# Fake-quantised product, mixture of experts, cross-attention, routed low-rank layer

A Trainium2 kernel in Tile, and a series of changes to it. Each change is traced through the code, then its result is given.

The kernel keeps four 128-token tiles `xs[t]` in SBUF and updates them in turn with a quantised product, a two-level top-2 mixture of experts and grouped cross-attention over 32 (group, tile) units; a 64-key routed low-rank layer is added to them on the way to `out`. TensorE writes into eight PSUM banks split over `psa` (four), `psb` (two) and `psq` (two); VectorE and ScalarE empty them, GpSimd does small arithmetic and indirect loads, and DMAs move 32-row blocks to finish transposes. The attention loop is pipelined by hand: a trip issues the scores of unit i + 2, the value product of unit i, the queries of unit i + 5 where there is one, and the output projection of unit i. Tracked dependences and tile slots order the engines, and `keep_in_program_order` additionally fixes the order of the loop's matmuls.

## The inputs

The reference program's inputs, by name, type and shape:

~~~text
x: float32 [2, 256, 512]
ctx_4096: float32 [2, 512, 512]
mask_1x1xSxS2_ff0: float32 [1, 1, 256, 512]
L0_xattn_x1_scale: float32 [1]
L0_xattn_x1_zp: float32 [1]
L0_xattn_x2_scale: float32 [1]
L0_xattn_x2_zp: float32 [1]
L0_ffn_router_w: float32 [512, 16]
L0_ffn_router_b: float32 [16]
L0_ffn_router_bias: float32 [16]
L0_ffn_ew1: float32 [16, 512, 128]
L0_ffn_eb1: float32 [16, 128]
L0_ffn_ew2: float32 [16, 512, 128]
L0_ffn_eb2: float32 [16, 128]
L0_ffn_ew3: float32 [16, 128, 512]
L0_ffn_eb3: float32 [16, 512]
L0_ffn_sw1: float32 [512, 256]
L0_ffn_sb1: float32 [256]
L0_ffn_sw2: float32 [512, 256]
L0_ffn_sb2: float32 [256]
L0_ffn_sw3: float32 [256, 512]
L0_ffn_sb3: float32 [512]
L1_xattn_q_proj_w: float32 [4096, 512]
L1_xattn_k_proj_w: float32 [1024, 512]
L1_xattn_v_proj_w: float32 [1024, 512]
L1_xattn_o_proj_w: float32 [512, 4096]
L1_xattn_q_norm_w: float32 [128]
L1_xattn_k_norm_w: float32 [128]
L1_ffn_A_w: float32 [512, 512]
L1_ffn_B_w: float32 [512, 512]
L1_ffn_Wq_w: float32 [16, 512]
L1_ffn_keys: float32 [64, 16]
~~~

## The kernel

This version passes the check below.

~~~python
from contextlib import ExitStack
import concourse.bass as bass
import concourse.tile as tile
from concourse import mybir
from concourse.masks import make_identity
from concourse._compat import with_exitstack
FP = mybir.dt.float32
BF = mybir.dt.bfloat16
I32 = mybir.dt.int32
AF = mybir.ActivationFunctionType
ALU = mybir.AluOpType
AX = mybir.AxisListType
P = 128
D = 512
KC = D // P
B, S, S2 = 2, 256, 512
NQ = P // 32
T = B * S
NT = T // P
M = B * S2 // P
NE, G, GE = 16, 4, 4
NX = NE + 2
NKV, REP, HD = 8, 4, 128
NL = 64
RANK = D // NL
RD = 16
LN_EPS = 1e-5
RMS_EPS = 1e-5
MAGIC = 12582912.0
BIG = 3.0e38
C_B1, C_B2, C_QN, C_KN = 0, NX, 2 * NX, 2 * NX + 1
@with_exitstack
def tile_fq_moe_xattn_lora(
    ctx: ExitStack,
    tc: tile.TileContext,
    x: bass.AP,
    cx: bass.AP,
    cxT: bass.AP,
    mask: bass.AP,
    fq: bass.AP,
    rw: bass.AP,
    rb: bass.AP,
    cols: bass.AP,
    wexp: bass.AP,
    b3: bass.AP,
    wkv: bass.AP,
    wqo: bass.AP,
    wab: bass.AP,
    wr: bass.AP,
    keysT: bass.AP,
    out: bass.AP,
):
    nc = tc.nc
    const = ctx.enter_context(tc.tile_pool(name="const", bufs=1))
    keep = ctx.enter_context(tc.tile_pool(name="keep", bufs=1))
    wring = ctx.enter_context(tc.tile_pool(name="wring", bufs=4))
    small = ctx.enter_context(tc.tile_pool(name="small", bufs=4))
    xwork = ctx.enter_context(tc.tile_pool(name="xwork", bufs=2))
    psa = ctx.enter_context(tc.tile_pool(name="psa", bufs=4, space=bass.MemoryType.PSUM))
    psb = ctx.enter_context(tc.tile_pool(name="psb", bufs=2, space=bass.MemoryType.PSUM))
    psq = ctx.enter_context(tc.tile_pool(name="psq", bufs=2, space=bass.MemoryType.PSUM))
    turns = [psb, psq]
    def bank_a(name):
        return psa.tile([P, 512], FP, tag="a", name=name)
    def bank_b(name):
        turns.append(turns.pop(0))
        return turns[-1].tile([P, 512], FP, tag="b", name=name)
    def weights(src, name):
        n = src.shape[1]
        t = wring.tile([P, 4, 512], FP, tag="w", name=name)
        nc.sync.dma_start(t[:, :n, :], src)
        return t
    ident = const.tile([P, P], FP, name="ident")
    make_identity(nc, ident)
    identb = const.tile([P, P], BF, name="identb")
    nc.gpsimd.tensor_copy(identb, ident)
    nhalf = const.tile([P, REP], FP, name="nhalf")
    nc.gpsimd.memset(nhalf, -0.5)
    fqs = const.tile([P, 4], FP, name="fqs")
    nc.scalar.dma_start(fqs, fq.partition_broadcast(P))
    onesb = const.tile([P, P], BF, name="onesb")
    nc.gpsimd.memset(onesb, 1.0)
    enum = const.tile([P, NE], FP, name="enum")
    nc.gpsimd.iota(
        enum, pattern=[[1, NE]], base=0, channel_multiplier=0, allow_small_or_imprecise_dtypes=True
    )
    pidx = const.tile([P, 1], FP, name="pidx")
    nc.gpsimd.iota(
        pidx, pattern=[[1, 1]], base=0, channel_multiplier=1, allow_small_or_imprecise_dtypes=True
    )
    colv = const.tile([P, 2 * NX + 2], FP, name="colv")
    nc.gpsimd.dma_start(colv, cols)
    qkn = const.tile([P, 1], FP, name="qkn")
    nc.gpsimd.tensor_tensor(
        qkn, colv[:, C_QN : C_QN + 1], colv[:, C_KN : C_KN + 1], ALU.mult
    )
    moe = ctx.enter_context(ExitStack())
    rtp = moe.enter_context(tc.tile_pool(name="rtp", bufs=1))
    mwork = moe.enter_context(tc.tile_pool(name="mwork", bufs=3))
    wpick = moe.enter_context(tc.tile_pool(name="wpick", bufs=2))
    sb3 = rtp.tile([P, D], FP, name="sb3")
    nc.gpsimd.dma_start(sb3, b3[NE : NE + 1, :].rearrange("a d -> (a d)").partition_broadcast(P))
    early = moe.enter_context(ExitStack())
    cbig = early.enter_context(tc.tile_pool(name="cbig", bufs=1))
    ework = early.enter_context(tc.tile_pool(name="ework", bufs=2))
    cwork = early.enter_context(tc.tile_pool(name="cwork", bufs=3))
    qwork = early.enter_context(tc.tile_pool(name="qwork", bufs=4))
    cT = cbig.tile([P, B, KC, S2], FP, tag="cT", name="cT")
    wk0 = wring.tile([P, KC, 512], FP, tag="w", name="wk0")
    xs = []
    for kc in range(KC):
        nc.sync.dma_start(cT[:, 0, kc, :], cxT[:, 0, kc, :])
        nc.scalar.dma_start(wk0[:, kc, :], wkv[0][:, kc, :])
        t = kc
        xt = keep.tile([P, D], FP, tag=f"x{t}", name=f"x{t}")
        nc.sync.dma_start(xt, x[t * P : (t + 1) * P, :])
        xs.append(xt)
    nc.sync.dma_start(cT[:, 1], cxT[:, 1])
    cts = []
    for m in range(M):
        ct = cwork.tile([P, D], FP, tag="ct", name=f"ct{m}")
        nc.sync.dma_start(ct, cx[m * P : (m + 1) * P, :])
        cts.append(ct)
    xnT = keep.tile([P, KC, T], FP, tag="xnT", name="xnT")
    kT = keep.tile([P, NQ, B, 2, KC, 4, 32], FP, tag="kT", name="kT")
    vv = keep.tile([P, M, NKV * HD], FP, tag="vv", name="vv")
    maskt = keep.tile([P, S // P, S2], FP, tag="mask", name="maskt")
    rfq = const.tile([P, 4], FP, name="rfq")
    nc.vector.reciprocal(rfq, fqs)
    def inv_sqrt(dst, src):
        n = src.shape[1]
        nc.gpsimd.tensor_tensor(dst, src, nhalf[:, :n], ALU.pow)
    def layernorm(dst, src):
        st = small.tile([P, nc.vector.BN_STATS_DIM], FP, tag="st", name="st")
        nc.vector.bn_stats(st, src)
        mv = small.tile([P, nc.vector.BN_AGGR_DIM], FP, tag="mv", name="mv")
        nc.vector.bn_aggr(mv, st)
        ve = small.tile([P, 1], FP, tag="ve", name="ve")
        nc.vector.tensor_scalar_add(ve, mv[:, 1:2], LN_EPS)
        rs = small.tile([P, 1], FP, tag="rs", name="rs")
        inv_sqrt(rs, ve)
        nc.vector.tensor_scalar(dst, src, mv[:, 0:1], rs, ALU.subtract, ALU.mult)
    def quantised(dst, src):
        nc.vector.tensor_scalar(src, src, 0.0, 255.0, ALU.max, ALU.min)
        nc.vector.tensor_scalar(dst, src, MAGIC, MAGIC + 128.0, ALU.add, ALU.subtract)
    def transposed(dst, src, name):
        pt = bank_b(name)
        n = dst.shape[1]
        for c in range(n):
            nc.tensor.transpose(pt[:, c * P : (c + 1) * P], src[:, c * P : (c + 1) * P], ident)
        nc.scalar.copy(dst, pt[:, : n * P].rearrange("p (c q) -> p c q", q=P))
    def context_product(c, w, m, name, bank=None):
        st = m % (S2 // P)
        ps = (bank or bank_a)(name)
        for kc in range(KC):
            nc.tensor.matmul(
                ps, lhsT=c[:, kc, st * P : (st + 1) * P], rhs=w[:, kc, :],
                start=(kc == 0), stop=(kc == KC - 1),
            )
        return ps
    def blocks_turned(z, src):
        nc.vector.transpose(z, src)
    def moved(engines, dst, z):
        for r in range(NQ):
            for a in range(NQ):
                w = (a + r) % NQ
                engines[a % len(engines)].dma_start(
                    dst[w * 32 : (w + 1) * 32, a], z[a * 32 : (a + 1) * 32, w]
                )
    xn_of = {}
    def normed(li, t):
        xn_of[t] = xwork.tile([P, D], FP, tag="xn", name=f"xn{li}_{t}")
        layernorm(xn_of[t], xs[t])
    def turned(li, t):
        transposed(xnT[:, :, t * P : (t + 1) * P], xn_of.pop(t), f"pxn{li}_{t}")
    def normed_and_transposed(li):
        for t in range(NT):
            normed(li, t)
            turned(li, t)
    fqd = const.tile([P, 8], FP, name="fqd")
    dd1, dd2, s12, s12d1, s12d2, call = (fqd[:, j : j + 1] for j in range(6))
    z_of = fqs.rearrange("p (k two) -> p k two", two=2)[:, :, 1]
    nc.gpsimd.tensor_scalar(fqd[:, 0:2], z_of, -1.0, 128.0, ALU.mult, ALU.add)
    nc.gpsimd.tensor_tensor(s12, fqs[:, 0:1], fqs[:, 2:3], ALU.mult)
    nc.gpsimd.tensor_scalar(fqd[:, 3:5], fqd[:, 0:2], s12, None, ALU.mult)
    nc.gpsimd.tensor_scalar(call, dd1, s12d2, float(D), ALU.mult, ALU.mult)
    zk = [
        vv[:, b * KC : (b + 1) * KC, 512:].rearrange("p w (m h j) -> p w m h j", m=KC, h=4)
        for b in range(B)
    ]
    def key_norm(hf, m, pk):
        sq = ework.tile([P, 4, HD], FP, tag="sq", name=f"ksq{hf}_{m}")
        nc.scalar.activation(sq, pk.rearrange("p (h d) -> p h d", d=HD), AF.Square)
        ss = small.tile([P, 4], FP, tag="kss", name=f"kss{hf}_{m}")
        nc.vector.tensor_reduce(ss, sq, AX.X, ALU.add)
        nc.vector.tensor_scalar(ss, ss, 1.0 / HD, RMS_EPS, ALU.mult, ALU.add)
        rk = small.tile([P, 4], FP, tag="krs", name=f"krs{hf}_{m}")
        inv_sqrt(rk, ss)
        kn = ework.tile([P, 4, HD], FP, tag="kn", name=f"kn{hf}_{m}")
        nc.vector.tensor_tensor(
            kn, pk.rearrange("p (h d) -> p h d", d=HD),
            rk.unsqueeze(2).to_broadcast([P, 4, HD]), ALU.mult,
        )
        b, mb = divmod(m, KC)
        blocks_turned(zk[b][:, :, mb].rearrange("p w h j -> p h w j"), kn.rearrange("p h d -> p (h d)"))
        if mb == KC - 1:
            dst = kT[:, :, b, hf].rearrange("p a m h j -> p a (m h j)")
            moved([nc.sync], dst, zk[b].rearrange("p w m h j -> p w (m h j)"))
            nc.scalar.mul(dst, dst, qkn)
    first = [bank_a(f"pk0_{m}") for m in range(M // B)]
    for kc in range(KC):
        for m, pk in enumerate(first):
            nc.tensor.matmul(
                pk, lhsT=cT[:, 0, kc, m * P : (m + 1) * P], rhs=wk0[:, kc, :],
                start=(kc == 0), stop=(kc == KC - 1),
            )
    q1T = cbig.tile([P, KC, T], BF, tag="q1T", name="q1T")
    rowq = const.tile([P, NT], FP, name="rowq")
    q1s = []
    for t in range(NT):
        xn = xwork.tile([P, D], FP, tag="xn", name=f"xn0_{t}")
        layernorm(xn, xs[t])
        nc.vector.tensor_scalar(xn, xn, rfq[:, 0:1], fqs[:, 1:2], ALU.mult, ALU.add)
        q1 = qwork.tile([P, D], BF, tag="q1", name=f"q1_{t}")
        quantised(q1, xn)
        junk = cbig.tile([P, D], BF, tag="junk", name=f"qjunk{t}")
        nc.scalar.activation(junk, q1, AF.Copy, accum_out=rowq[:, t : t + 1])
        q1s.append(q1)
    second = [context_product(cT[:, 1], wk0, m, f"pk0_{m}", bank_b) for m in (4, 5)]
    for m, pk in enumerate(first):
        key_norm(0, m, pk)
    for tt in range(NT // 2):
        pt = turns[0].tile([P, 2, D], BF, tag="b", name=f"pxq{tt}")
        turns.append(turns.pop(0))
        for k in range(2):
            for c in range(KC):
                nc.tensor.transpose(
                    pt[:, k, c * P : (c + 1) * P], q1s[2 * tt + k][:, c * P : (c + 1) * P], identb
                )
        nc.scalar.copy(
            q1T[:, :, 2 * tt * P : (2 * tt + 2) * P].rearrange("p c (k q) -> p k c q", k=2),
            pt.rearrange("p k (c q) -> p k c q", q=P),
        )
    for m, pk in zip((4, 5), second):
        key_norm(0, m, pk)
    cq = cbig.tile([P, M, D], BF, tag="cq", name="cq")
    shift = const.tile([P, 1], FP, name="shift")
    nc.gpsimd.memset(shift, -(MAGIC + 128.0))
    rowc = const.tile([P, NT], FP, name="rowc")
    nc.vector.tensor_scalar(rowc, rowq, s12d2, call, ALU.mult, ALU.add)
    for b in range(B):
        for m in range(b * KC, (b + 1) * KC):
            ct = cts[m]
            nc.scalar.activation(ct, ct, AF.Relu, scale=rfq[:, 2:3], bias=fqs[:, 3:4])
            nc.vector.tensor_scalar(ct, ct, 255.0, MAGIC, ALU.min, ALU.add)
            nc.scalar.activation(cq[:, m, :], ct, AF.Identity, bias=shift)
        m = 6 + b
        key_norm(0, m, context_product(cT[:, 1], wk0, m, f"pk0_{m}"))
        pcol = bank_b(f"pcol{b}")
        for kc in range(KC):
            nc.tensor.matmul(
                pcol, lhsT=onesb, rhs=cq[:, b * KC + kc, :],
                start=(kc == 0), stop=(kc == KC - 1),
            )
        colc = xwork.tile([P, D], FP, tag="xn", name=f"colc{b}")
        nc.scalar.mul(colc, pcol, s12d1)
        for t in range(b * NT // B, (b + 1) * NT // B):
            nc.vector.scalar_tensor_tensor(
                xs[t], xs[t], rowc[:, t : t + 1], colc, ALU.add, ALU.add
            )
            po = bank_b(f"pfq{t}")
            for kc in range(KC):
                nc.tensor.matmul(
                    po, lhsT=q1T[:, kc, t * P : (t + 1) * P], rhs=cq[:, b * KC + kc, :],
                    start=(kc == 0), stop=(kc == KC - 1),
                )
            nc.vector.scalar_tensor_tensor(xs[t], po, s12, xs[t], ALU.mult, ALU.add)
    rws = const.tile([P, KC, NE], FP, name="rws")
    nc.sync.dma_start(rws, rw)
    rbs = const.tile([P, 2 * NE], FP, name="rbs")
    nc.sync.dma_start(rbs, rb.partition_broadcast(P))
    nc.sync.dma_start(maskt, mask.rearrange("(a p) s -> p a s", p=P))
    wrs = const.tile([P, KC, RD], FP, name="wrs")
    nc.sync.dma_start(wrs, wr)
    keyss = const.tile([RD, NL], FP, name="keyss")
    nc.sync.dma_start(keyss, keysT)
    before = rtp.tile([P, NE, NE], FP, name="before")
    nc.gpsimd.memset(before, 1.0)
    nc.gpsimd.affine_select(
        out=before, in_=before, compare_op=ALU.is_ge, fill=0.0,
        base=-1, pattern=[[1, NE], [-1, NE]], channel_multiplier=0,
    )
    normed_and_transposed(1)
    sc = rtp.tile([P, NT, NE], FP, name="sc")
    for t in range(NT):
        pl = bank_b(f"plog{t}")
        for kc in range(KC):
            nc.tensor.matmul(
                pl[:, :NE], lhsT=xnT[:, kc, t * P : (t + 1) * P], rhs=rws[:, kc, :],
                start=(kc == 0), stop=(kc == KC - 1),
            )
        lg = small.tile([P, NE], FP, tag="lg", name=f"lg{t}")
        nc.vector.tensor_add(lg, pl[:, :NE], rbs[:, :NE])
        nm = small.tile([P, 1], FP, tag="lnm", name=f"lnm{t}")
        nc.vector.tensor_reduce(nm, lg, AX.X, ALU.max, negate=True)
        sm = small.tile([P, 1], FP, tag="lsm", name=f"lsm{t}")
        nc.scalar.activation(lg, lg, AF.Exp, bias=nm, accum_out=sm)
        rs = small.tile([P, 1], FP, tag="lrs", name=f"lrs{t}")
        nc.vector.reciprocal(rs, sm)
        nc.vector.scalar_tensor_tensor(sc[:, t, :], lg, rs, rbs[:, NE:], ALU.mult, ALU.add)
    def ranks(vals, n, name):
        k = vals.shape[1]
        other = vals.unsqueeze(2).to_broadcast([P, k, n, n])
        own = vals.unsqueeze(3).to_broadcast([P, k, n, n])
        gt = rtp.tile([P, k, n, n], FP, tag="gt", name=f"gt{name}")
        eq = rtp.tile([P, k, n, n], FP, tag="eq", name=f"eq{name}")
        nc.vector.tensor_tensor(gt, other, own, ALU.is_gt)
        nc.vector.tensor_tensor(eq, other, own, ALU.is_equal)
        nc.vector.tensor_tensor(
            eq, eq, before[:, :n, :n].unsqueeze(1).to_broadcast([P, k, n, n]), ALU.mult
        )
        nc.vector.tensor_add(gt, gt, eq)
        rk = rtp.tile([P, k, n], FP, name=f"rank{name}")
        nc.vector.tensor_reduce(rk, gt, AX.X, ALU.add)
        return rk
    sc_g = sc.rearrange("p t (g k) -> p (t g) k", k=GE)
    gm = rtp.tile([P, NT, G], FP, name="gm")
    nc.vector.tensor_reduce(gm.rearrange("p t g -> p (t g)"), sc_g, AX.X, ALU.max)
    grank = ranks(gm, G, "g").rearrange("p t g -> p (t g)")
    gkeep = rtp.tile([P, NT * G], FP, name="gkeep")
    nc.vector.tensor_scalar(gkeep, grank, 2.0, None, ALU.is_lt)
    goff = rtp.tile([P, NT * G], FP, name="goff")
    nc.vector.tensor_scalar(goff, gkeep, BIG, BIG, ALU.mult, ALU.subtract)
    mk = rtp.tile([P, NT, NE], FP, name="mk")
    mk_g = mk.rearrange("p t (g k) -> p (t g) k", k=GE)
    nc.vector.tensor_tensor(
        mk_g, sc_g, gkeep.unsqueeze(2).to_broadcast([P, NT * G, GE]), ALU.mult
    )
    nc.vector.tensor_tensor(
        mk_g, mk_g, goff.unsqueeze(2).to_broadcast([P, NT * G, GE]), ALU.add
    )
    erank = ranks(mk, NE, "e")
    gate = rtp.tile([P, NT, NE], FP, name="gate")
    nc.vector.scalar_tensor_tensor(gate, erank, 2.0, sc, ALU.is_lt, ALU.mult)
    sel = rtp.tile([P, NT, NE], BF, name="sel")
    nc.vector.tensor_scalar(sel, erank, 2.0, None, ALU.is_lt)
    pcnt = bank_b("pcnt")
    nc.tensor.matmul(
        pcnt[:, : NT * NE], lhsT=onesb, rhs=sel.rearrange("p t e -> p (t e)"),
        start=True, stop=True,
    )
    cnt = rtp.tile([P, NE], FP, name="cnt")
    nc.vector.tensor_reduce(
        cnt, pcnt[:, : NT * NE].rearrange("p (t e) -> p e t", e=NE), AX.X, ALU.add
    )
    act = rtp.tile([P, 1, NE], FP, name="act")
    nc.vector.tensor_scalar(act[:, 0, :], cnt, 0.5, None, ALU.is_gt)
    arank = ranks(act, NE, "a")
    nactf = rtp.tile([P, 1], FP, name="nactf")
    nc.vector.tensor_reduce(nactf, act[:, 0, :], AX.X, ALU.add)
    nacti = rtp.tile([P, 1], I32, name="nacti")
    nc.vector.tensor_copy(nacti, nactf)
    def picked(pool, r, name):
        def looked_up(table, tag):
            junk = pool.tile([P, NE], FP, tag="junk", name=f"junk{tag}{name}")
            o = pool.tile([P, 1], FP, tag=tag, name=f"{tag}{name}")
            nc.vector.scalar_tensor_tensor(
                junk, arank[:, 0, :], r, table, ALU.is_equal, ALU.mult, accum_out=o
            )
            return o
        ef = looked_up(enum, "ef")
        ri = pool.tile([P, 2], I32, tag="ri", name=f"ri{name}")
        nc.vector.tensor_scalar(ri[:, 0:1], ef, float(P), pidx, ALU.mult, ALU.add)
        nc.vector.tensor_copy(ri[:, 1:2], ef)
        w = pool.tile([P, 3 * D], FP, tag="wd", name=f"wd{name}")
        nc.gpsimd.indirect_dma_start(
            out=w, out_offset=None, in_=wexp.rearrange("e p j d -> (e p) (j d)"),
            in_offset=bass.IndirectOffsetOnAxis(ap=ri[:, 0:1], axis=0),
        )
        bb = pool.tile([P, D], FP, tag="bb", name=f"bb{name}")
        nc.gpsimd.indirect_dma_start(
            out=bb, out_offset=None, in_=b3,
            in_offset=bass.IndirectOffsetOnAxis(ap=ri[:, 1:2], axis=0),
        )
        b1 = looked_up(colv[:, C_B1 : C_B1 + NE], "b1")
        b2 = looked_up(colv[:, C_B2 : C_B2 + NE], "b2")
        gs = [looked_up(gate[:, t, :], f"g{t}") for t in range(NT)]
        return w.rearrange("p (j d) -> p j d", d=D), bb, b1, b2, gs
    static = [picked(wpick, float(r), f"r{r}") for r in range(2)]
    for t in range(NT):
        nc.vector.tensor_add(xs[t], xs[t], sb3)
        for r in range(2):
            nc.vector.scalar_tensor_tensor(
                xs[t], static[r][1], static[r][4][t], xs[t], ALU.mult, ALU.add
            )
    w = weights(wkv[1], "wk1")
    for m in range(M):
        key_norm(1, m, context_product(cT[:, m * P // S2], w, m, f"pk1_{m}"))
    w = weights(wkv[2], "wv0")
    for m in range(M):
        pv = context_product(cT[:, m * P // S2], w, m, f"pv0_{m}")
        nc.scalar.copy(vv[:, m, :512], pv)
    early.close()
    def hidden(w, b1, b2, name):
        hs = []
        for j in range(2):
            ph = bank_b(f"ph{name}_{j}")
            for kc in range(KC):
                nc.tensor.matmul(
                    ph, lhsT=w[:, j, kc * P : (kc + 1) * P], rhs=xnT[:, kc, :],
                    start=(kc == 0), stop=(kc == KC - 1),
                )
            hs.append(ph)
        a = xwork.tile([P, T], FP, tag="xn", name=f"a{name}")
        nc.scalar.activation(a, hs[0], AF.Silu, bias=b1)
        h = mwork.tile([P, T], FP, tag="h", name=f"h{name}")
        nc.vector.scalar_tensor_tensor(h, hs[1], b2, a, ALU.add, ALU.mult)
        return h
    def put_out(ys, h, w3, start, stop):
        for t in range(NT):
            nc.tensor.matmul(
                ys[t], lhsT=h[:, t * P : (t + 1) * P], rhs=w3, start=start, stop=stop
            )
    def add_gated(ys, gs):
        for t in range(NT):
            nc.vector.scalar_tensor_tensor(xs[t], ys[t], gs[t], xs[t], ALU.mult, ALU.add)
    shared = []
    for j in range(2):
        e = NE + j
        w = weights(wexp[e], f"we{e}")
        shared.append((
            hidden(w, colv[:, C_B1 + e : C_B1 + e + 1], colv[:, C_B2 + e : C_B2 + e + 1], f"s{j}"),
            w,
        ))
    h0 = hidden(static[0][0], static[0][2], static[0][3], "r0")
    ys = [bank_a(f"ysh{t}") for t in range(NT)]
    for j, (h, w) in enumerate(shared):
        put_out(ys, h, w[:, 2, :], j == 0, j == 1)
    for t in range(NT):
        nc.vector.tensor_add(xs[t], xs[t], ys[t])
    h1 = hidden(static[1][0], static[1][2], static[1][3], "r1")
    for r, h in enumerate((h0, h1)):
        ys = [bank_a(f"yr{r}_{t}") for t in range(NT)]
        put_out(ys, h, static[r][0][:, 2, :], True, True)
        add_gated(ys, static[r][4])
    wv1 = weights(wkv[3], "wv1")
    cT1 = [weights(cxT[:, b], f"cT1_{b}") for b in range(B)]
    wqs, wos = {0: weights(wqo[0, 0], "wq0")}, {}
    nact = nc.values_load(nacti[0:1, 0:1], min_val=2, max_val=NE)
    with tc.If(nact > 2):
        with ExitStack() as more:
            mpool = more.enter_context(tc.tile_pool(name="mpool", bufs=1))
            cur = mpool.tile([P, 1], FP, name="cur")
            nc.vector.memset(cur, 1.0)
            with tc.For_i(2, nact, 1):
                nc.vector.tensor_scalar_add(cur, cur, 1.0)
                w, bb, b1, b2, gs = picked(mpool, cur, "m")
                for t in range(NT):
                    nc.vector.scalar_tensor_tensor(xs[t], bb, gs[t], xs[t], ALU.mult, ALU.add)
                h = hidden(w, b1, b2, "m")
                ys = [bank_a(f"ym{t}") for t in range(NT)]
                put_out(ys, h, w[:, 2, :], True, True)
                add_gated(ys, gs)
    moe.close()
    with ExitStack() as att:
        qpool = att.enter_context(tc.tile_pool(name="qpool", bufs=2))
        zqp = att.enter_context(tc.tile_pool(name="zqp", bufs=1))
        qtp = att.enter_context(tc.tile_pool(name="qtp", bufs=2))
        opool = att.enter_context(tc.tile_pool(name="opool", bufs=2))
        spool = att.enter_context(tc.tile_pool(name="spool", bufs=6))
        zpool = att.enter_context(tc.tile_pool(name="zpool", bufs=2))
        ptp = att.enter_context(tc.tile_pool(name="ptp", bufs=2))
        astat = att.enter_context(tc.tile_pool(name="astat", bufs=10))
        wsump = att.enter_context(tc.tile_pool(name="wsump", bufs=1))
        usum = att.enter_context(tc.tile_pool(name="usum", bufs=1))
        fwork = att.enter_context(tc.tile_pool(name="fwork", bufs=2))
        units = [(g, t) for g in range(NKV) for t in range(NT)]
        in_order = [False]
        def product(*args, **kw):
            ins = nc.tensor.matmul(*args, **kw)
            return tc.keep_in_program_order(ins) if in_order[0] else ins
        def values(ms):
            for m in ms:
                pv = context_product(cT1[m * P // S2], wv1, m, f"pv1_{m}")
                nc.scalar.copy(vv[:, m, 512:], pv)
        def normed_queries(g, tiles, pqs):
            qns, rqs = [], []
            for t, pq in zip(tiles, pqs):
                qn = qpool.tile([P, REP, HD], FP, tag="qn", name=f"qn{g}_{t}")
                nc.scalar.activation(qn, pq.rearrange("p (h d) -> p h d", d=HD), AF.Square)
                qns.append(qn)
            for t, qn in zip(tiles, qns):
                ss = small.tile([P, REP], FP, tag="qss", name=f"qss{g}_{t}")
                nc.vector.tensor_reduce(ss, qn, AX.X, ALU.add)
                nc.vector.tensor_scalar_add(ss, ss, HD * RMS_EPS)
                rq = small.tile([P, REP], FP, tag="qrs", name=f"qrs{g}_{t}")
                inv_sqrt(rq, ss)
                rqs.append(rq)
            for t, pq, qn, rq in zip(tiles, pqs, qns, rqs):
                nc.vector.tensor_tensor(
                    qn, pq.rearrange("p (h d) -> p h d", d=HD),
                    rq.unsqueeze(2).to_broadcast([P, REP, HD]), ALU.mult,
                )
                if t % 2 == 0:
                    zq_of[g, t // 2] = zqp.tile(
                        [P, NQ, 32, 2, REP], FP, tag="zq", name=f"zq{g}_{t // 2}"
                    )
                blocks_turned(
                    zq_of[g, t // 2][:, :, :, t % 2].rearrange("p w j h -> p h w j"),
                    qn.rearrange("p h d -> p (h d)"),
                )
            if t % 2 == 1:
                qT = qtp.tile([P, NQ, 32, 2, REP], FP, tag="qT", name=f"qT{g}_{t // 2}")
                moved(
                    [nc.gpsimd, nc.sync] if (g, t) in ((0, 1), (NKV - 1, 3)) else [nc.gpsimd],
                    qT.rearrange("p a j t h -> p a (j t h)"),
                    zq_of.pop((g, t // 2)).rearrange("p w j t h -> p w (j t h)"),
                )
                qT_of[g, t // 2] = qT.rearrange("p a j t h -> p (a j) t h")
        xsum = wsump.tile([P, 3, 2, B, P], FP, tag="xsum", name="xsum")
        def token_sums():
            a = xnT.rearrange("p (i k) (b o q) -> p i k b o q", i=2, b=B, o=2)
            a11, a12 = a[:, 0, :, :, 0], a[:, 1, :, :, 0]
            a21, a22 = a[:, 0, :, :, 1], a[:, 1, :, :, 1]
            s2, s3, s4 = (xsum[:, j] for j in range(3))
            nc.vector.tensor_tensor(s3, a11, a21, ALU.subtract)
            nc.vector.tensor_tensor(a21, a21, a22, ALU.add)
            nc.vector.tensor_tensor(s2, a21, a11, ALU.subtract)
            nc.vector.tensor_tensor(s4, a12, s2, ALU.subtract)
        def weight_sums(g):
            w = wqs[g].rearrange("p (i k) (j n) -> p i j k n", i=2, j=2)
            b11, b12, b21, b22 = w[:, 0, 0], w[:, 0, 1], w[:, 1, 0], w[:, 1, 1]
            t2, t3 = (
                wsump.tile([P, 2, 256], FP, tag=f"t{j}", name=f"t{j}_{g}") for j in (2, 3)
            )
            nc.gpsimd.tensor_tensor(t3, b22, b12, ALU.subtract)
            nc.gpsimd.tensor_tensor(b12, b12, b11, ALU.subtract)
            nc.gpsimd.tensor_tensor(t2, b22, b12, ALU.subtract)
            wsum_of[g] = [b11, b21, b22, b12, t2, t3]
        def last_weight_sum(g):
            t4 = wsump.tile([P, 2, 256], FP, tag="t4", name=f"t4_{g}")
            nc.gpsimd.tensor_tensor(t4, wsum_of[g][1], wsum_of[g][4], ALU.subtract)
            wsum_of[g].append(t4)
        def block_product(dst, xblock, wblock, first=False):
            ins = [
                product(
                    dst, lhsT=xblock[:, k], rhs=wblock[:, k],
                    start=first and k == 0, stop=k == 1, skip_group_check=True,
                )
                for k in range(2)
            ]
            return ins[0].ins
        def queries_begun(g, b):
            a = xnT.rearrange("p (i k) (b o q) -> p i b o k q", i=2, b=B, o=2)
            b11, b21, b22, t1, t2, t3 = wsum_of[g][:6]
            pe, po = (
                psq.tile([P, 2, 256], FP, tag="b", name=f"pq{g}_{2 * b + o}") for o in range(2)
            )
            of_e = block_product(pe[:, 0], a[:, 0, b, 0], b11, True)
            of_o = block_product(po[:, 1], xsum[:, 0, :, b], t2, True)
            with tc.issue_after(of_o):
                block_product(po[:, 0], xsum[:, 1, :, b], t3)
            with tc.issue_after(of_e):
                block_product(pe[:, 1], a[:, 0, b, 1], t1)
            u2 = usum.tile([P, 256], FP, tag="u2", name=f"u2_{g}_{b}")
            nc.scalar.copy(u2, pe[:, 0])
            nc.vector.tensor_tensor(u2, u2, po[:, 1], ALU.add)
            u3 = usum.tile([P, 256], FP, tag="u3", name=f"u3_{g}_{b}")
            nc.vector.tensor_tensor(u3, u2, po[:, 0], ALU.add)
            nc.vector.tensor_tensor(po[:, 1], u3, pe[:, 1], ALU.add)
            begun[g, b] = pe, po, u2
        def queries_ended(g, b):
            a = xnT.rearrange("p (i k) (b o q) -> p i b o k q", i=2, b=B, o=2)
            b11, b21, b22, t1, t2, t3, t4 = wsum_of[g]
            pe, po, u2 = begun.pop((g, b))
            block_product(pe[:, 0], a[:, 1, b, 0], b21)
            block_product(po[:, 0], a[:, 1, b, 1], t4)
            block_product(pe[:, 1], xsum[:, 2, :, b], b22)
            nc.vector.tensor_tensor(po[:, 0], u2, po[:, 0], ALU.add)
            nc.vector.tensor_tensor(pe[:, 1], u2, pe[:, 1], ALU.add)
            normed_queries(
                g, (2 * b, 2 * b + 1), [q.rearrange("p j n -> p (j n)") for q in (pe, po)]
            )
        def plain_queries(g, t):
            pq = psq.tile([P, 512], FP, tag="b", name=f"pq{g}_{t}")
            for kc in range(KC):
                product(
                    pq, lhsT=xnT[:, kc, t * P : (t + 1) * P], rhs=wqs[g][:, kc, :],
                    start=(kc == 0), stop=(kc == KC - 1),
                )
            normed_queries(g, (t,), (pq,))
        def probs(g, t, qT):
            b, mt = divmod(t, S // P)
            z = zpool.tile([P, NQ, S2 // P, REP, 32], FP, tag="z", name=f"z{g}_{t}")
            for h in range(REP):
                sps = bank_a(f"ps{g}_{t}_{h}")
                product(
                    sps, lhsT=qT[:, :, t % 2, h],
                    rhs=kT[:, :, b, g // 4, :, g % 4, :].rearrange("p a m j -> p m a j"),
                    start=True, stop=True,
                )
                s = spool.tile([P, S2], FP, tag="s", name=f"s{g}_{t}_{h}")
                nm = astat.tile([P, 1], FP, tag="nm", name=f"nm{g}_{t}_{h}")
                nc.vector.tensor_tensor_reduce(
                    out=s, in0=sps, in1=maskt[:, mt, :], scale=-1.0, scalar=BIG,
                    op0=ALU.add, op1=ALU.min, accum_out=nm,
                )
                sm = astat.tile([P, 1], FP, tag="sm", name=f"sm{g}_{t}_{h}")
                nc.scalar.activation(s, s, AF.Exp, bias=nm, scale=-1.0, accum_out=sm)
                rs = astat.tile([P, 1], FP, tag="rs", name=f"rs{g}_{t}_{h}")
                nc.vector.reciprocal(rs, sm)
                nc.vector.tensor_scalar_mul(s, s, rs)
                blocks_turned(z[:, :, :, h, :].rearrange("p w c j -> p c w j"), s)
            pT = ptp.tile([P, NQ, S2 // P, REP, 32], FP, tag="pT", name=f"pT{g}_{t}")
            moved(
                [nc.sync, nc.gpsimd] if g == NKV - 1 else [nc.sync],
                pT.rearrange("p a c h j -> p a (c h j)"),
                z.rearrange("p w c h j -> p w (c h j)"),
            )
            return pT
        def attend(g, t, pT):
            b = t // (S // P)
            po = bank_b(f"pav{g}_{t}")
            for c in range(S2 // P):
                product(
                    po, lhsT=vv[:, b * (S2 // P) + c, g * HD : (g + 1) * HD],
                    rhs=pT[:, :, c, :, :],
                    start=(c == 0), stop=(c == S2 // P - 1),
                )
            oT = opool.tile([P, REP, NQ, 32], FP, tag="oT", name=f"oT{g}_{t}")
            nc.scalar.copy(
                oT.rearrange("p h a j -> p a h j"),
                po.rearrange("p (a h j) -> p a h j", a=NQ, h=REP),
            )
            return oT
        def project(g, t, oT):
            px = bank_b(f"px{g}_{t}")
            for h in range(REP):
                product(
                    px, lhsT=oT[:, h].rearrange("p a j -> p (a j)"), rhs=wos[g][:, h, :],
                    start=(h == 0), stop=(h == REP - 1),
                )
            nc.vector.tensor_add(xs[t], xs[t], px)
        wab_of, f_of = [], {}
        def gates_in(t):
            rows = slice(t * P, (t + 1) * P)
            turned(3, t)
            pq = bank_b(f"pqr{t}")
            for kc in range(KC):
                nc.tensor.matmul(
                    pq[:RD, :P], lhsT=wrs[:, kc, :], rhs=xnT[:, kc, rows],
                    start=(kc == 0), stop=(kc == KC - 1),
                )
            qr = fwork.tile([RD, P], FP, tag="qr", name=f"qr{t}")
            nc.scalar.copy(qr, pq[:RD, :P])
            psc = bank_b(f"psc{t}")
            nc.tensor.matmul(psc[:, :NL], lhsT=qr, rhs=keyss, start=True, stop=True)
            pz = bank_a(f"pz{t}")
            for kc in range(KC):
                nc.tensor.matmul(
                    pz, lhsT=xnT[:, kc, rows], rhs=wab_of[0][:, kc, :],
                    start=(kc == 0), stop=(kc == KC - 1),
                )
            s = fwork.tile([P, NL], FP, tag="fs", name=f"fs{t}")
            nc.vector.tensor_copy(s, psc[:, :NL])
            top = fwork.tile([P, 8], FP, tag="top", name=f"top{t}")
            nc.vector.max(out=top, in_=s)
            r1 = fwork.tile([P, NL], FP, tag="r1", name=f"r1_{t}")
            nc.vector.match_replace(out=r1, in_to_replace=top, in_values=s, imm_value=-BIG)
            nxt = fwork.tile([P, 8], FP, tag="nxt", name=f"nxt{t}")
            nc.vector.max(out=nxt, in_=r1)
            r2 = fwork.tile([P, NL], FP, tag="r2", name=f"r2_{t}")
            nc.vector.match_replace(out=r2, in_to_replace=nxt, in_values=r1, imm_value=-BIG)
            nm = fwork.tile([P, 1], FP, tag="fnm", name=f"fnm{t}")
            nc.vector.tensor_scalar_mul(nm, top[:, 0:1], -1.0)
            ex = fwork.tile([P, NL], FP, tag="ex", name=f"ex{t}")
            nc.scalar.activation(ex, s, AF.Exp, bias=nm)
            ga = fwork.tile([P, NL], FP, tag="ga", name=f"ga{t}")
            nc.vector.scalar_tensor_tensor(ga, r2, -BIG, ex, ALU.is_le, ALU.mult)
            sm = fwork.tile([P, 1], FP, tag="fsm", name=f"fsm{t}")
            nc.vector.tensor_reduce(sm, ga, AX.X, ALU.add)
            rs = fwork.tile([P, 1], FP, tag="frs", name=f"frs{t}")
            nc.vector.reciprocal(rs, sm)
            nc.vector.tensor_scalar(ga, ga, rs, 2.0, ALU.mult, ALU.mult)
            zg = qpool.tile([P, NL, RANK], FP, tag="qn", name=f"zg{t}")
            nc.vector.tensor_tensor(
                zg, pz.rearrange("p (e r) -> p e r", r=RANK),
                ga.unsqueeze(2).to_broadcast([P, NL, RANK]), ALU.mult,
            )
            f_of[t] = zg
        def ranked_out(t):
            zT = opool.tile([P, KC, P], FP, tag="oT", name=f"zT{t}")
            transposed(zT, f_of.pop(t).rearrange("p e r -> p (e r)"), f"pzT{t}")
            po = bank_a(f"pout{t}")
            for kc in range(KC):
                nc.tensor.matmul(
                    po, lhsT=zT[:, kc, :], rhs=wab_of[1][:, kc, :],
                    start=(kc == 0), stop=(kc == KC - 1),
                )
            ot = spool.tile([P, D], FP, tag="s", name=f"ot{t}")
            nc.vector.tensor_add(ot, xs[t], po)
            nc.sync.dma_start(out[t * P : (t + 1) * P, :], ot)
        zq_of, qT_of, pT_of, wsum_of, begun = {}, {}, {}, {}, {}
        n = len(units)
        def next_queries(u):
            g, t = units[u]
            if g == 0:
                plain_queries(g, t)
            elif t % 2 == 0:
                queries_begun(g, t // 2)
            else:
                queries_ended(g, t // 2)
            if t == 0 and g + 1 < NKV:
                wqs[g + 1] = weights(wqo[g + 1, 0], f"wq{g + 1}")
            if t == 2:
                wos[g] = weights(wqo[g, 1], f"wo{g}")
                if g + 1 < NKV:
                    weight_sums(g + 1)
            if t == 3 and g + 1 < NKV:
                last_weight_sum(g + 1)
        def next_probs(u):
            g, t = units[u]
            pT_of[u] = probs(g, t, qT_of[g, t // 2])
        turns.pop(turns.index(psq))
        values((0,))
        normed_and_transposed(2)
        next_queries(0)
        next_queries(1)
        values((1, 2, 3))
        next_queries(2)
        next_queries(3)
        next_probs(0)
        token_sums()
        values((4,))
        next_probs(1)
        values((5,))
        next_queries(4)
        values((6, 7))
        in_order[0] = True
        for i in range(n - NT):
            if i + 5 < n:
                next_probs(i + 2)
                oT = attend(*units[i], pT_of.pop(i))
                next_queries(i + 5)
            else:
                wab_of.extend(weights(wab[k], f"wab{k}") for k in range(2))
                oT = attend(*units[i], pT_of.pop(i))
                next_probs(i + 2)
            project(*units[i], oT)
        in_order[0] = False
        turns.append(psq)
        i, g = n - NT, NKV - 1
        oT = attend(g, 0, pT_of.pop(i))
        next_probs(i + 2)
        project(g, 0, oT)
        normed(3, 0)
        oT = attend(g, 1, pT_of.pop(i + 1))
        next_probs(i + 3)
        project(g, 1, oT)
        normed(3, 1)
        gates_in(0)
        oT = attend(g, 2, pT_of.pop(i + 2))
        gates_in(1)
        project(g, 2, oT)
        normed(3, 2)
        ranked_out(0)
        oT = attend(g, 3, pT_of.pop(i + 3))
        ranked_out(1)
        project(g, 3, oT)
        normed(3, 3)
        gates_in(2)
        gates_in(3)
        ranked_out(2)
        ranked_out(3)
_INS = ["x", "cx", "cxT", "mask", "fq", "rw", "rb", "cols", "wexp", "b3", "wkv", "wqo", "wab", "wr", "keysT"]
def _layout(i):
    import numpy as np
    a = {k: np.asarray(v) for k, v in i.items()}
    f0, at, f1 = "L0_ffn_", "L1_xattn_", "L1_ffn_"
    def chunked(w):
        return w.reshape(KC, P, -1).transpose(1, 0, 2)
    exp = []
    for e in range(NE):
        exp.append((a[f0 + "ew1"][e], a[f0 + "ew2"][e], a[f0 + "ew3"][e]))
    for j in range(2):
        c = slice(j * P, (j + 1) * P)
        exp.append((a[f0 + "sw1"][:, c], a[f0 + "sw2"][:, c], a[f0 + "sw3"][c]))
    wexp = np.stack(
        [np.stack([chunked(u).reshape(P, D), chunked(v).reshape(P, D), w], axis=1) for u, v, w in exp]
    )
    cols = np.concatenate(
        [
            a[f0 + "eb1"].T, a[f0 + "sb1"].reshape(2, P).T,
            a[f0 + "eb2"].T, a[f0 + "sb2"].reshape(2, P).T,
            a[at + "q_norm_w"][:, None], a[at + "k_norm_w"][:, None],
        ],
        axis=1,
    )
    wk, wv = chunked(a[at + "k_proj_w"].T), chunked(a[at + "v_proj_w"].T)
    wkv = np.stack([wk[:, :, :512], wk[:, :, 512:], wv[:, :, :512], wv[:, :, 512:]])
    wq = chunked(a[at + "q_proj_w"].T)
    wo = a[at + "o_proj_w"].T.reshape(NKV, REP, HD, D).transpose(0, 2, 1, 3)
    wqo = np.stack(
        [np.stack([wq[:, :, g * 512 : (g + 1) * 512], wo[g]]) for g in range(NKV)]
    )
    cx = a["ctx_4096"]
    n = "L0_xattn_"
    laid = {
        "x": a["x"].reshape(T, D),
        "cx": cx.reshape(B * S2, D),
        "cxT": cx.transpose(2, 0, 1).reshape(KC, P, B, S2).transpose(1, 2, 0, 3),
        "mask": a["mask_1x1xSxS2_ff0"].reshape(S, S2),
        "fq": np.concatenate([a[n + "x1_scale"], a[n + "x1_zp"], a[n + "x2_scale"], a[n + "x2_zp"]]),
        "rw": chunked(a[f0 + "router_w"]),
        "rb": np.concatenate([a[f0 + "router_b"], a[f0 + "router_bias"]]),
        "cols": cols,
        "wexp": wexp,
        "b3": np.concatenate([a[f0 + "eb3"], a[f0 + "sb3"][None]]),
        "wkv": wkv,
        "wqo": wqo,
        "wab": np.stack([chunked(a[f1 + "A_w"].T), chunked(a[f1 + "B_w"].T)]),
        "wr": chunked(a[f1 + "Wq_w"].T),
        "keysT": a[f1 + "keys"].T,
    }
    return {k: np.ascontiguousarray(v) for k, v in laid.items()}
def kernel(**inputs):
    import concourse.bacc as _bacc
    from concourse.bass_utils import run_bass_kernel_spmd as _run
    nc = _bacc.Bacc("TRN2", target_bir_lowering=False, num_devices=1)
    laid = _layout(inputs)
    arrays, args = {}, []
    for name in _INS:
        v = laid[name]
        arrays[f"in_{name}_dram"] = v
        args.append(
            nc.dram_tensor(f"in_{name}_dram", v.shape, mybir.dt.from_np(v.dtype), kind="ExternalInput").ap()
        )
    args.append(nc.dram_tensor("out_0_dram", (T, D), FP, kind="ExternalOutput").ap())
    with tile.TileContext(nc) as tc:
        tile_fq_moe_xattn_lora(tc, *args)
    r = _run(nc, [arrays], core_ids=[0])
    return r.results[0]["out_0_dram"].reshape(B, S, D)
~~~

## The check

Each version is built for the chip and then run in the instruction-level simulator with its race detector on. The run must end, and the outputs must be finite and agree with the reference within bounds. A version can fail by a data race (a PSUM bank conflict among them), a semaphore race, a deadlock, NaN or inf, wrong values, a read of memory that it has not written, or a refusal by the build. The simulator fills memory that was never written with NaN and refuses most reads of bytes that still belong to an earlier tile. Tile gives a tile its slot at its first write; tiles of one tag take their slots in the order in which the code first writes them, while other ready work may be reordered; a deadlock over slots is found when the kernel is built.

## Change 1, to the kernel above

~~~diff
--- before.py
+++ after.py
@@ -88,6 +88,8 @@
     nc.gpsimd.iota(
         pidx, pattern=[[1, 1]], base=0, channel_multiplier=1, allow_small_or_imprecise_dtypes=True
     )
+    sb3 = const.tile([P, D], FP, name="sb3")
+    nc.gpsimd.dma_start(sb3, b3[NE : NE + 1, :].rearrange("a d -> (a d)").partition_broadcast(P))
     colv = const.tile([P, 2 * NX + 2], FP, name="colv")
     nc.gpsimd.dma_start(colv, cols)
     qkn = const.tile([P, 1], FP, name="qkn")
@@ -98,8 +100,6 @@
     rtp = moe.enter_context(tc.tile_pool(name="rtp", bufs=1))
     mwork = moe.enter_context(tc.tile_pool(name="mwork", bufs=3))
     wpick = moe.enter_context(tc.tile_pool(name="wpick", bufs=2))
-    sb3 = rtp.tile([P, D], FP, name="sb3")
-    nc.gpsimd.dma_start(sb3, b3[NE : NE + 1, :].rearrange("a d -> (a d)").partition_broadcast(P))
     early = moe.enter_context(ExitStack())
     cbig = early.enter_context(tc.tile_pool(name="cbig", bufs=1))
     ework = early.enter_context(tc.tile_pool(name="ework", bufs=2))
~~~

The change moves the sb3 tile from the rtp pool to the const pool and issues its gpsimd DMA earlier, before the colv load. Two things are to be checked: whether SBUF holds the const pool with sb3 in it beside the pools open in every later phase, and whether the adds of sb3 into xs[t] read it only after its DMA has landed.

`const` stays open to the end of the kernel. Its 18 tiles, rows padded to 32 bytes, take 2.375 KiB per partition, and `sb3` adds 512 × 4 bytes, giving 4.375. In the expert phase `rtp` shrinks by the same 2 KiB, so that phase is unchanged.

In attention `rtp` is closed. `keep` 84, `wring` 32, `small` 1.625 and `xwork` 4 bring the sum to 126. `qpool` 4, `zqp` 4, `qtp` 8, `opool` 4, `spool` 12, `zpool` 16, `ptp` 16, `astat` 0.9375, `wsump` 12 and `usum` 2 bring it to 204.9375. The Trainium skill, page "SBUF — State Buffer", leaves 224 − 16 = 208 KiB, so at most 3.0625 remain. `fwork` has eleven tags of 1952 bytes together, twice: 3.8125 KiB. It does not fit.

`sb3` has one slot and one writer, its DMA. `nc.vector.tensor_add(xs[t], xs[t], sb3)` is a tracked reader and waits for that DMA's completion, so the order holds. The build stops at `fwork`.

Verdict: the build refuses it.

Result: the version was refused by the build.

~~~text
ValueError: Not enough space for pool "fwork" with 3.8125 kb per partition, max_allocated=0 in MemoryType.SB. There was 2.90625 kb per partition left
  Pool allocated at kernel.py:476
  line 840, in kernel: tile_fq_moe_xattn_lora(tc, *args)
~~~

## Change 2, to the kernel above

~~~diff
--- before.py
+++ after.py
@@ -467,7 +467,7 @@
         zqp = att.enter_context(tc.tile_pool(name="zqp", bufs=1))
         qtp = att.enter_context(tc.tile_pool(name="qtp", bufs=2))
         opool = att.enter_context(tc.tile_pool(name="opool", bufs=2))
-        spool = att.enter_context(tc.tile_pool(name="spool", bufs=6))
+        spool = att.enter_context(tc.tile_pool(name="spool", bufs=5))
         zpool = att.enter_context(tc.tile_pool(name="zpool", bufs=2))
         ptp = att.enter_context(tc.tile_pool(name="ptp", bufs=2))
         astat = att.enter_context(tc.tile_pool(name="astat", bufs=10))
@@ -475,10 +475,6 @@
         usum = att.enter_context(tc.tile_pool(name="usum", bufs=1))
         fwork = att.enter_context(tc.tile_pool(name="fwork", bufs=2))
         units = [(g, t) for g in range(NKV) for t in range(NT)]
-        in_order = [False]
-        def product(*args, **kw):
-            ins = nc.tensor.matmul(*args, **kw)
-            return tc.keep_in_program_order(ins) if in_order[0] else ins
         def values(ms):
             for m in ms:
                 pv = context_product(cT1[m * P // S2], wv1, m, f"pv1_{m}")
@@ -543,7 +539,7 @@
             wsum_of[g].append(t4)
         def block_product(dst, xblock, wblock, first=False):
             ins = [
-                product(
+                nc.tensor.matmul(
                     dst, lhsT=xblock[:, k], rhs=wblock[:, k],
                     start=first and k == 0, stop=k == 1, skip_group_check=True,
                 )
@@ -584,7 +580,7 @@
         def plain_queries(g, t):
             pq = psq.tile([P, 512], FP, tag="b", name=f"pq{g}_{t}")
             for kc in range(KC):
-                product(
+                nc.tensor.matmul(
                     pq, lhsT=xnT[:, kc, t * P : (t + 1) * P], rhs=wqs[g][:, kc, :],
                     start=(kc == 0), stop=(kc == KC - 1),
                 )
@@ -594,7 +590,7 @@
             z = zpool.tile([P, NQ, S2 // P, REP, 32], FP, tag="z", name=f"z{g}_{t}")
             for h in range(REP):
                 sps = bank_a(f"ps{g}_{t}_{h}")
-                product(
+                nc.tensor.matmul(
                     sps, lhsT=qT[:, :, t % 2, h],
                     rhs=kT[:, :, b, g // 4, :, g % 4, :].rearrange("p a m j -> p m a j"),
                     start=True, stop=True,
@@ -622,7 +618,7 @@
             b = t // (S // P)
             po = bank_b(f"pav{g}_{t}")
             for c in range(S2 // P):
-                product(
+                nc.tensor.matmul(
                     po, lhsT=vv[:, b * (S2 // P) + c, g * HD : (g + 1) * HD],
                     rhs=pT[:, :, c, :, :],
                     start=(c == 0), stop=(c == S2 // P - 1),
@@ -636,7 +632,7 @@
         def project(g, t, oT):
             px = bank_b(f"px{g}_{t}")
             for h in range(REP):
-                product(
+                nc.tensor.matmul(
                     px, lhsT=oT[:, h].rearrange("p a j -> p (a j)"), rhs=wos[g][:, h, :],
                     start=(h == 0), stop=(h == REP - 1),
                 )
@@ -736,7 +732,6 @@
         values((5,))
         next_queries(4)
         values((6, 7))
-        in_order[0] = True
         for i in range(n - NT):
             if i + 5 < n:
                 next_probs(i + 2)
@@ -747,7 +742,6 @@
                 oT = attend(*units[i], pT_of.pop(i))
                 next_probs(i + 2)
             project(*units[i], oT)
-        in_order[0] = False
         turns.append(psq)
         i, g = n - NT, NKV - 1
         oT = attend(g, 0, pT_of.pop(i))
~~~

The change removes product and its keep_in_program_order calls, so the attention matmuls become plain nc.tensor.matmul calls, and cuts spool from six buffers to five. Two things are to be checked: whether the start=True matmul in each pe and po bank of queries_begun precedes every other matmul into that bank, and whether the tag "s" tiles can take five slots without a circular wait.

`block_product` sets `start=first and k == 0`, so `pe` and `po` each get one start matmul, returned as `of_e` and `of_o`. `tc.issue_after(of_o)` puts both `po[:, 0]` matmuls behind it, and `tc.issue_after(of_e)` both `pe[:, 1]` matmuls. The k = 1 partners rewrite the same bytes, a tracked dependence. The products of `queries_ended` rewrite bytes that `u2`, `u3` or `po[:, 1]` were computed from, so they come later still. The Trainium skill, page "TensorE: Matmul & The Clock Gate", has matmuls complete in program order; both starts precede the rest.

With five slots, "s" tile (u, h) reuses (u−1, h−1), or (u−2, 3) for h = 0. Its last reader is `blocks_turned` into z(u−1) or z(u−2). z(u−1) reuses z(u−3), emptied by 16 DMAs into pT(u−3), which reuses pT(u−5), released by `attend` of u−5, printed before `probs` of u. Score banks reuse those of earlier scores or value products. pT(u) waits for `attend` of u−2, which needs no tile of unit u. The `ot` tiles reuse slots of units 30 and 31. No circle closes.

Verdict: it passes the check.

Result: the version passed the check.

## Change 3, on top of change 2

~~~diff
--- before.py
+++ after.py
@@ -467,11 +467,11 @@
         zqp = att.enter_context(tc.tile_pool(name="zqp", bufs=1))
         qtp = att.enter_context(tc.tile_pool(name="qtp", bufs=2))
         opool = att.enter_context(tc.tile_pool(name="opool", bufs=2))
-        spool = att.enter_context(tc.tile_pool(name="spool", bufs=5))
+        spool = att.enter_context(tc.tile_pool(name="spool", bufs=6))
         zpool = att.enter_context(tc.tile_pool(name="zpool", bufs=2))
         ptp = att.enter_context(tc.tile_pool(name="ptp", bufs=2))
         astat = att.enter_context(tc.tile_pool(name="astat", bufs=10))
-        wsump = att.enter_context(tc.tile_pool(name="wsump", bufs=1))
+        wsump = att.enter_context(tc.tile_pool(name="wsump", bufs=2))
         usum = att.enter_context(tc.tile_pool(name="usum", bufs=1))
         fwork = att.enter_context(tc.tile_pool(name="fwork", bufs=2))
         units = [(g, t) for g in range(NKV) for t in range(NT)]
~~~

The change raises spool from five buffers to six and wsump from one to two, which gives xsum, t2, t3 and t4 two slots each. Two things are to be checked: whether SBUF holds the enlarged wsump and spool beside the other pools open during attention, and whether each t2, t3 and t4 slot is rewritten only after the block_product calls reading its earlier tile.

`wsump` holds four tags. `xsum` is 3 × 2 × 2 × 128 fp32 values, 6 KiB per partition, and `t2`, `t3` and `t4` are 2 × 256 values, 2 KiB each. One set takes 12 KiB, and two buffers of every tag take 24.

Before `wsump` is placed, `const` 2.375, `keep` 84, `wring` 32, `small` 1.625 and `xwork` 4 make 124 KiB. `qpool` 4, `zqp` 4, `qtp` 8, `opool` 4, `spool` 6 × 2 = 12, `zpool` 16, `ptp` 16 and `astat` 0.9375 bring the sum to 188.9375. Out of 208 usable KiB that leaves at most 19.0625, less than 24, with `usum` and `fwork` still to come.

For the second place, with two slots `t2` of group g + 2 reuses that of group g. Its readers are `queries_begun` and `last_weight_sum` of group g, all printed before `weight_sums(g + 2)`, and the slot is released only after them. `t3` and `t4` follow the same order. Reuse is safe, but the build refuses the pool `wsump`.

Verdict: the build refuses it.

Result: the version was refused by the build.

~~~text
ValueError: Not enough space for pool "wsump" with 24 kb per partition, max_allocated=0 in MemoryType.SB. There was 18.90625 kb per partition left
  Pool allocated at kernel.py:474
  line 834, in kernel: tile_fq_moe_xattn_lora(tc, *args)
~~~

## Change 4, on top of change 2

~~~diff
--- before.py
+++ after.py
@@ -467,7 +467,7 @@
         zqp = att.enter_context(tc.tile_pool(name="zqp", bufs=1))
         qtp = att.enter_context(tc.tile_pool(name="qtp", bufs=2))
         opool = att.enter_context(tc.tile_pool(name="opool", bufs=2))
-        spool = att.enter_context(tc.tile_pool(name="spool", bufs=5))
+        spool = att.enter_context(tc.tile_pool(name="spool", bufs=6))
         zpool = att.enter_context(tc.tile_pool(name="zpool", bufs=2))
         ptp = att.enter_context(tc.tile_pool(name="ptp", bufs=2))
         astat = att.enter_context(tc.tile_pool(name="astat", bufs=10))
~~~

The change raises spool from five buffers to six and leaves the attention matmuls free to be reordered. Two things are to be checked: whether the tiles of probs and ranked_out can take the six "s" slots without a circular wait involving the PSUM, z and pT slots, and whether SBUF holds the sixth slot beside the other pools open during attention.

Numbering the "s" tiles 4u + h, six slots make (u, h) reuse (u−1, h−2) for h ≥ 2 and (u−2, h+2) otherwise. The holder is released by `blocks_turned` into z(u−1) or z(u−2). z(u−1) reuses z(u−3), emptied by 16 DMAs into pT(u−3), and that slot was released by `attend` of u−5, printed before `probs` of u. A score bank in `psa` reuses the bank of an earlier score, freed once `tensor_tensor_reduce` has filled its "s" tile, or of a value product, freed by its copy into `vv`.

Among these tiles, the one wait on later code is pT(u) on `attend` of u−2. That call needs pT(u−2) and a `psb` bank freed by an earlier copy or `xs` add, and nothing of unit u. The four `ot` tiles reuse (30, 2), (30, 3), (31, 0) and (31, 1), whose readers are printed earlier. No wait leads back to its start.

Six "s" tiles take 12 KiB. The pools open throughout take 124 and the other attention pools 70.75, so 206.75 of 208 usable KiB are taken.

Verdict: it passes the check.

Result: the version passed the check.

## Change 5, to the kernel above

~~~diff
--- before.py
+++ after.py
@@ -223,15 +223,14 @@
         nc.vector.tensor_scalar(xn, xn, rfq[:, 0:1], fqs[:, 1:2], ALU.mult, ALU.add)
         q1 = qwork.tile([P, D], BF, tag="q1", name=f"q1_{t}")
         quantised(q1, xn)
-        junk = cbig.tile([P, D], BF, tag="junk", name=f"qjunk{t}")
+        junk = xwork.tile([P, D], BF, tag="junk", name=f"qjunk{t}", bufs=1)
         nc.scalar.activation(junk, q1, AF.Copy, accum_out=rowq[:, t : t + 1])
         q1s.append(q1)
     second = [context_product(cT[:, 1], wk0, m, f"pk0_{m}", bank_b) for m in (4, 5)]
     for m, pk in enumerate(first):
         key_norm(0, m, pk)
     for tt in range(NT // 2):
-        pt = turns[0].tile([P, 2, D], BF, tag="b", name=f"pxq{tt}")
-        turns.append(turns.pop(0))
+        pt = psb.tile([P, 2, D], BF, tag="b", name=f"pxq{tt}")
         for k in range(2):
             for c in range(KC):
                 nc.tensor.transpose(
~~~

The change allocates the junk tile from xwork with one buffer instead of from cbig, and takes both pxq tiles from psb without rotating turns. Two things are to be checked: whether both pxq tiles can get psb slots while pk0_4 still awaits key_norm, and whether SBUF holds junk in xwork beside the pools open in every later phase.

`bank_b` gives pk0_4 a `psb` slot and pk0_5 a `psq` slot, after which `turns` reads `psb`, `psq` again. `pxq0` takes the second `psb` slot. `pxq1` needs one too, while pk0_4 holds its slot until `key_norm(0, m, pk)` with m = 4, printed after the loop. The slot of `pxq0` is released by its `nc.scalar.copy` into `q1T`, which needs eight transposes of `q1s[0]` and `q1s[1]` and nothing of pk0_4. So `pxq1` gets that slot or pk0_4's without a circle, since `key_norm` of pk0_4 needs no pxq tile. The removed line rotated `turns` twice, back to the same order, so `pcol0` still comes from `psb`.

`junk` is 512 × 2 bytes, 1 KiB with `bufs=1`. Four ScalarE activations write it and nothing reads it. `xwork` becomes 5 KiB and `cbig` 28, and the pools open throughout take 125. With `rtp` 12.625, `mwork` 6, `wpick` 16.625, `cbig` 28, `ework` 8, `cwork` 6 and `qwork` 4, the early phase takes 206.25. Attention adds 82.75 to 125: 207.75. Both stay under 208 KiB.

Verdict: it passes the check.

Result: the version passed the check.

## Change 6, to the kernel above

~~~diff
--- before.py
+++ after.py
@@ -613,8 +613,7 @@
                 blocks_turned(z[:, :, :, h, :].rearrange("p w c j -> p c w j"), s)
             pT = ptp.tile([P, NQ, S2 // P, REP, 32], FP, tag="pT", name=f"pT{g}_{t}")
             moved(
-                [nc.sync, nc.gpsimd] if g == NKV - 1 else [nc.sync],
-                pT.rearrange("p a c h j -> p a (c h j)"),
+                [nc.sync], pT.rearrange("p a c h j -> p a (c h j)"),
                 z.rearrange("p w c h j -> p w (c h j)"),
             )
             return pT
@@ -622,7 +621,7 @@
             b = t // (S // P)
             po = bank_b(f"pav{g}_{t}")
             for c in range(S2 // P):
-                product(
+                nc.tensor.matmul(
                     po, lhsT=vv[:, b * (S2 // P) + c, g * HD : (g + 1) * HD],
                     rhs=pT[:, :, c, :, :],
                     start=(c == 0), stop=(c == S2 // P - 1),
~~~

The change issues the last group's pT moves from nc.sync alone and makes attend's matmuls plain nc.tensor.matmul calls, outside the kept program order. Two things are to be checked: whether the pav and px tiles can take psb slots without a circular wait against the matmuls still kept in order, and whether attend reads each pT only after all its moved DMAs have landed.

In trip i the matmuls that still go through `product` are the four scores of unit i + 2, the block products of unit i + 5 and the four `project` matmuls of unit i. In the loop `turns` holds only `psb`, whose two slots go to pav(i), px(i), pav(i+1) in turn. pav(i) needs a slot freed by the oT copy of pav(i−1) or the `xs` add of px(i−1), and pav(0) one freed by a copy into `xnT`. oT(i−1) reuses oT(i−3), freed by `project` of i−3. The scores of i + 2 wait, through "s", z and pT, on `attend` of units before i, and the block products on `psq` banks freed by `normed_queries`, and through it on qT slots freed by earlier scores. So nothing kept ahead of px(i) waits for code printed after it, and px(i) then waits for oT(i), its weights and a slot freed by earlier code. No circle closes. The four `attend` matmuls share the bytes of `po`, so c = 0 with `start` stays first.

`moved` issues 16 DMAs, one per pair (w, a) with w = (a + r) % 4. `rhs=pT[:, :, c, :, :]` spans all 128 partitions and all four a, so the tracked read depends on all 16 and waits for each one's full completion, whichever queue issued it.

Verdict: it passes the check.

Result: the version passed the check.
